# A change to a kernel

A Trainium2 kernel in Tile. Each change is traced through the code before it is run; then its result is given, and at the end why.

## The inputs

From the reference program:

~~~python
kernel_name = 'mk_prb_d1_jaxref_r2_1632b0'
~~~

The reference program's inputs, by name, type and shape:

~~~text
L0_attn_x: float32 [8, 1024, 512]
L0_attn_wq: float32 [512, 16, 32]
L0_attn_wk: float32 [512, 16, 32]
L0_attn_wv: float32 [512, 16, 32]
L0_attn_wo: float32 [512, 512]
L0_attn_omega: float32 [128, 32]
L0_attn_ln1_g: float32 [512]
L0_attn_ln1_b: float32 [512]
L0_attn_w1: float32 [512, 2048]
L0_attn_b1: float32 [2048]
L0_attn_w2: float32 [2048, 512]
L0_attn_b2: float32 [512]
L0_attn_ln2_g: float32 [512]
L0_attn_ln2_b: float32 [512]
L0_ffn_W_r: float32 [512, 512]
L0_ffn_W_k: float32 [512, 512]
L0_ffn_W_v: float32 [512, 512]
L0_ffn_mu_r: float32 [512]
L0_ffn_mu_k: float32 [512]
~~~

## The kernel

This version passes the check below.

~~~python
import heapq
import math
from contextlib import ExitStack
from itertools import islice
import concourse.bass as bass
import concourse.tile as tile
from concourse import mybir
from concourse._compat import with_exitstack
F32 = mybir.dt.float32
F16 = mybir.dt.float16
I32 = mybir.dt.int32
AF = mybir.ActivationFunctionType
ALU = mybir.AluOpType
AX = mybir.AxisListType
PSUM = bass.MemoryType.PSUM
DRAM = bass.MemoryType.DRAM
NB, S, D = 8, 1024, 512
H, HK, M = 16, 32, 128
FF = 2048
NG = 4
BLK = 512
XO = 16
NBK = NB * S // BLK
SX = 4.0
SW = 256.0
SV = 4.0
SU = 16.0
SG = 16.0
SKA = 4.0
KSC = 32.0 ** -0.25
EPSP = 0.375
LNA = math.log(EPSP / (1e-6 * 128.0 ** 0.5))
ZSUM = 2.0 ** 8
BF16 = mybir.dt.bfloat16
QLO = ['p', 'v', 'p', 'v']
BF16 = mybir.dt.bfloat16
NU = NB * 8
KPOOL = {"v", "skk", "e2", "ekh", "ekl", "kvp0", "kvp1", "kvp2", "kvp3", "kvb0", "kvb1", "kvb2", "kvb3",
         "xt", "nbL", "mvL", "mxk", "bik", "nsqk", "kvr", "kvz", "eps"}
CPOOL = {"xb", "mx4", "xs", "df", "xm", "kr", "rsg"}
QPOOL = {"xq", "skq", "eq", "pq", "nm", "rc", "ot", "oT", "mxq", "biq", "nsqq", "zq", "epq", "w1s"}
U2_BUFS = 6
WPOOL = {"v": 4, "q": 1}
LASTF = 10
CM0 = 6
TK = 72.55
TQ = 72.6
TC = 78.8
TM = 81.6
QT = (0.68, 0.77, 0.86, 0.95)
QDT = (0.27, 0.49)
QDF = (0.45, 0.75)
QF = (0.10, 0.30, 0.52, 0.90)
@with_exitstack
def block_kernel(ctx, tc, x, wq, wk, wv, wo, om3, ln1_g, ln1_b, w1, b1, w2, b2,
                 ln2_g, ln2_b, wr, wkk, wvv, mu_r, mu_k, out):
    nc = tc.nc
    dram = ctx.enter_context(tc.tile_pool(name="dram", bufs=1, space=DRAM))
    xn_d = [dram.tile([128, D], F32, name=f"xnd{i}") for i in range(NB * 8)]
    xt_d = [dram.tile([128, 2, 4, BLK], F16, name=f"xtd{i}") for i in range(NBK)]
    w1_d = [dram.tile([128, 2, 4, 128], F16, name=f"w1d{i}") for i in range(16)]
    w2_d = [dram.tile([128, 2, 512], F16, name=f"w2d{i}") for i in range(16)]
    z_d = [dram.tile([128, NG, 2, 4, 33], F16, name=f"zd{i}") for i in range(NB)]
    ep_d = [dram.tile([128, NG, 4, 33], F32, name=f"epd{i}") for i in range(NB)]
    ff_d = [dram.tile([128, D], F32, name=f"ffd{i}") for i in range(NB * 8)]
    pmm = ctx.enter_context(tc.tile_pool(name="pmm", bufs=2, space=PSUM))
    mem = {"n": 0}
    def mmt(shape, name):
        mem["n"] += 1
        if "px" in mem and mem["n"] % 3 == 0:
            return mem["px"].tile(shape, F32, name=name, tag="mm")
        return pmm.tile(shape, F32, name=name, tag="mm")
    wp = ctx.enter_context(tc.tile_pool(name="wA", bufs=1))
    sp = ctx.enter_context(tc.tile_pool(name="spA", bufs=2))
    low = ExitStack()
    early = ExitStack()
    proj = ExitStack()
    last = ExitStack()
    qctx = ExitStack()
    mctx = ExitStack()
    pools = {}
    P = {}
    pin = {"pe": None}
    def open_k():
        pools["wk"] = early.enter_context(tc.tile_pool(name="wK", bufs=1, side="right"))
        pools["k"] = early.enter_context(tc.tile_pool(name="spK", bufs=2, side="right"))
    def open_c():
        pools["wc"] = low.enter_context(tc.tile_pool(name="wC", bufs=1))
        pools["c"] = low.enter_context(tc.tile_pool(name="spC", bufs=2))
    def open_q():
        early.close()
        pools["wq"] = qctx.enter_context(tc.tile_pool(name="wQ", bufs=1, side="right"))
        pools["q"] = qctx.enter_context(tc.tile_pool(name="spQ", bufs=2, side="right"))
    def open_m():
        low.close()
        pools["wm"] = mctx.enter_context(tc.tile_pool(name="wM", bufs=1))
        pools["m"] = mctx.enter_context(tc.tile_pool(name="spM", bufs=2))
    def open_p():
        mem["px"] = proj.enter_context(tc.tile_pool(name="pmx", bufs=1, space=PSUM))
        pac = proj.enter_context(tc.tile_pool(name="pac", bufs=1, space=PSUM))
        ppj = proj.enter_context(tc.tile_pool(name="ppj", bufs=2, space=PSUM, side="right"))
        P["pj"] = (ppj, "pj", [128, 2, 4, 128])
        P["ac"] = (pac, "ac", [128, 512])
        mem["ac"] = pst("kac", "ac")
    def after(ins, name):
        tc.add_manual_dep(
            ins, name, mybir.DependencyInfo(mybir.DependencyClass.NoSync, mybir.DependencyReason.DATA),
            reason="issue order",
        )
    def chained(key, r):
        if key in pin:
            if pin[key]:
                after(r.ins, pin[key])
            pin[key] = r.ins.name
        return r
    def mm(*a, **k):
        return chained("pe", nc.tensor.matmul(*a, **k))
    def mm3(ps, stat, mov, sel_s, sel_m):
        n = 0
        for c in range(4):
            for a, w in ((0, 0), (0, 1), (1, 0)):
                mm(ps, sel_s(stat[a], c), sel_m(mov[w], c), start=(n == 0), stop=(n == 11))
                n += 1
    def tail_banks():
        for key in ("act", "dve", "gps", "spq"):
            pin[key] = None
        proj.close()
        del mem["px"]
        pS = last.enter_context(tc.tile_pool(name="pS", bufs=2, space=PSUM, reuse_waits="tile"))
        P["pj"] = (pS, "pS", [128, 1, 4, 128])
        P["ac"] = (pS, "pS", [128, 512])
        mem["acc"] = mctx.enter_context(
            tc.tile_pool(name="pacc", bufs=4, space=PSUM, side="right", reuse_waits="tile")
        )
    def end_banks():
        last.close()
        mem["pw"] = mctx.enter_context(tc.tile_pool(name="pw", bufs=2, space=PSUM, reuse_waits="tile"))
    def st(shape, dt, name, bufs=2, tag=None):
        tag = tag or name
        pool = pools["k"] if tag in KPOOL else pools["c"] if tag in CPOOL else pools["q"] if tag in QPOOL else sp
        return pool.tile(shape, dt, name=name, tag=tag, bufs=bufs)
    def sm_(shape, dt, name, bufs=2, tag=None):
        return pools["m"].tile(shape, dt, name=name, tag=tag or name, bufs=bufs)
    def pst(name, k):
        pool, tag, shape = P[k]
        return pool.tile(shape, F32, name=name, tag=tag)
    def pac_t(name, n, pat=None, at=None, **kw):
        t = pst(name, "ac")[:, 0:n] if at is None else mem["ac"][:, at:at + n]
        return t.rearrange(pat, **kw) if pat else t
    class Pinned:
        def __init__(self, eng, key):
            self.eng, self.key = eng, key
            pin[key] = None
        def __getattr__(self, nm):
            f = getattr(self.eng, nm)
            return lambda *a, **k: chained(self.key, f(*a, **k))
    dve, act, gps, spq = (
        Pinned(nc.vector, "dve"), Pinned(nc.scalar, "act"), Pinned(nc.gpsimd, "gps"), Pinned(nc.sync, "spq")
    )
    def us(t):
        return t / 15.4
    MM3 = 2.56
    def slot_pe(j):
        q = j + 8
        o = 2 if j % 4 in (1, 2) and 0 < j < 59 else 0
        f = j < 4 * NBK
        return [(0.0, MM3 * f), (2.56, MM3 * f), (5.12, MM3 * (j > 0)), (7.68, 0.6 * (q - 1 < NU)),
                (8.28, MM3 * (q + 1 < NU)), (10.84, MM3 * f), (13.4, 0.6 * (q - 1 < NU)), (14.0, MM3 * o),
                (16.56, MM3 * f), (19.12, 0.22 * (q < NU)), (19.34, MM3 * (j > 0)), (21.9, 0.22 * (q < NU)),
                (22.12, MM3 * f), (24.68, 0.22 * (q < NU)), (24.9, MM3 * f), (27.46, 0.22 * (q < NU))]
    warps = {}
    def warp(j, t):
        while t >= 27.68:
            j, t = j + 1, t - 27.68
        if j not in warps:
            r, tab = 0.0, []
            for a, d in slot_pe(j):
                d = max(d, 0.02)
                tab.append((a, r, d))
                r += d
            warps[j] = tab, r
        tab, ln = warps[j]
        a, r, d = [e for e in tab if e[0] <= t + 1e-6][-1]
        nx = min([e[0] for e in tab if e[0] > t + 1e-6], default=27.68)
        return TM + j + (r + (t - a) / (nx - a) * d) / ln
    def Y(j, t):
        return 0 if j is None else (warp(j, t),)
    def stats(pool, t, mv, tag, bufs=2):
        bst = pool.tile([128, 6], F32, name="bst" + tag, tag="bst" + tag, bufs=bufs)
        dve.bn_stats(bst, t)
        dve.bn_aggr(mv, bst)
    def rsqrt(pool, mv, eps, tag, scale=1.0, bufs=2):
        n = mv.shape[1]
        def sm(nm):
            return pool.tile([128, n], F32, name=nm + tag, tag=nm + tag, bufs=bufs)
        v = sm("va")
        dve.tensor_scalar(v, mv[:, :, 1], eps, None, ALU.add)
        y = sm("rs")
        yi = y.bitcast(I32)
        dve.tensor_scalar(yi, v.bitcast(I32), 1, None, ALU.logical_shift_right)
        dve.tensor_scalar(yi, yi, -1, 0x5F3759DF, ALU.mult, ALU.add)
        w = sm("nw")
        dve.tensor_tensor(w, v, y, ALU.mult)
        dve.tensor_tensor(w, w, y, ALU.mult)
        dve.scalar_tensor_tensor(w, w, -10.0 / 3.0, w, ALU.add, ALU.mult)
        dve.scalar_tensor_tensor(y, w, 5.0, y, ALU.add, ALU.mult)
        kap = -3.0 * scale / 16.0
        dve.scalar_tensor_tensor(w, v, kap * 9.0 / 64.0, y, ALU.mult, ALU.mult)
        dve.tensor_tensor(w, w, y, ALU.mult)
        dve.scalar_tensor_tensor(y, w, -3.0 * kap, y, ALU.add, ALU.mult)
        return y
    def ln_stats(pool, ts, eps, tag, scale=1.0, bufs=2):
        n = len(ts)
        mv = pool.tile([128, n, 2], F32, name="mv" + tag, tag="mv" + tag, bufs=bufs)
        for i, t in enumerate(ts):
            stats(pool, t, mv[:, i, :], tag, bufs)
        y = rsqrt(pool, mv, eps, tag, scale, bufs)
        return [(mv[:, i, 0:1], y[:, i:i + 1]) for i in range(n)]
    ones16 = wp.tile([128, 128], F16)
    gps.memset(ones16, 1.0)
    zmean = wp.tile([128, 128], BF16)
    gps.memset(zmean, 1.0 / ZSUM)
    epsc = wp.tile([128, 1], F32)
    gps.memset(epsc, EPSP)
    lnac = wp.tile([128, 1], F32)
    gps.memset(lnac, LNA)
    oms = wp.tile([96, 128], F16)
    mur = wp.tile([128, 4], F32)
    muk = wp.tile([128, 4], F32)
    def consts():
        o3 = sp.tile([96, 128], F32, tag="e", bufs=4, name="o3")
        spq.dma_start(out=o3, in_=om3)
        omf = sp.tile([96, 128], F16, tag="e", bufs=4, name="omf")
        act.activation(omf, o3, AF.Copy, scale=SU)
        oml = sp.tile([96, 128], F16, tag="e", bufs=4, name="oml")
        dve.scalar_tensor_tensor(oml, o3, SU, omf, ALU.mult, ALU.subtract)
        dve.tensor_copy(oms[0:64, :], omf[0:64, :])
        dve.tensor_copy(oms[64:96, :], oml[64:96, :])
        spq.dma_start(out=mur, in_=mu_r)
        spq.dma_start(out=muk, in_=mu_k)
    W = {}
    WSRC = {"v": wv, "k": wk, "q": wq, "fk": wkk, "fr": wr, "fv": wvv, "o": wo}
    def load_w(nm):
        pool = pools["wk"] if nm in "vk" else wp if nm == "q" else pools["wq"] if nm == "o" else pools["wc"]
        wh = pool.tile([128, 4, 512], F16, name="wh" + nm)
        wl = pool.tile([128, 4, 512], F16, name="wl" + nm)
        W[nm] = (wh, wl)
        n = 4 if nm == "v" else 2
        for c0 in range(0, 4, n):
            sts = []
            for c in range(c0, c0 + n):
                t = sp.tile([128, 512], F32, name="wst", tag="e", bufs=4)
                spq.dma_start(out=t, in_=WSRC[nm][c * 128:(c + 1) * 128, :])
                sts.append(t)
            yield 0.35
            for c, t in zip(range(c0, c0 + n), sts):
                act.activation(wh[:, c, :], t, AF.Copy, scale=SW)
                if nm in WPOOL and c < WPOOL[nm]:
                    act.activation(t, t, AF.Copy, scale=SW)
                    gps.tensor_tensor(wl[:, c, :], t, wh[:, c, :], ALU.subtract)
                else:
                    dve.scalar_tensor_tensor(wl[:, c, :], t, SW, wh[:, c, :], ALU.mult, ALU.subtract)
                yield 0.1
    xblk = {}
    xbt = {}
    xst = {}
    xts = {}
    xmv = {}
    vt = {}
    stk = {}
    kst = {}
    nrm = {}
    qst = {}
    kvp = {}
    kvz = {}
    ots = {}
    zq = {}
    xq = {}
    def Lx(i):
        xt = xts[i] = st([128, D], F32, "xt", 6)
        spq.dma_start(out=xt, in_=x[i * 128:(i + 1) * 128, :])
    def Ls(i):
        n, k = divmod(i, 4)
        if k == 0:
            xmv[n] = st([128, 4, 2], F32, "mvL", 2)
        stats(pools["k"], xts[i], xmv[n][:, k, :], "L")
    def Lr(n):
        mv = xmv[n]
        y = rsqrt(pools["k"], mv, 1e-5, "L", SX)
        nb = st([128, 4], F32, "nbL", 2)
        dve.scalar_tensor_tensor(nb, mv[:, :, 0], -1.0, y, ALU.mult, ALU.mult)
        xst[n] = (nb, y)
    def Ln(b, j):
        blk = j // 4
        i = b * 8 + j
        if j % 4 == 0:
            xb = st([128, 2, 4, XO + BLK], F16, "xb", 3)
            if blk == 0:
                gps.memset(xb[:, :, :, XO - 1:XO], 0.0)
            else:
                gps.tensor_copy(
                    xb[:, :, :, XO - 1:XO], xbt[b, blk - 1][:, :, :, XO + BLK - 1:XO + BLK]
                )
            xbt[b, blk] = xb
            xblk[b, blk] = (xb[:, 0], xb[:, 1])
        xb = xbt[b, blk]
        tt = slice((j % 4) * 128 + XO, (j % 4) * 128 + XO + 128)
        xt = xts.pop(i)
        nb, rs = xst[i // 4]
        act.activation(xt, xt, AF.Identity, bias=nb[:, i % 4:i % 4 + 1], scale=rs[:, i % 4:i % 4 + 1])
        yield us(0.65)
        hl = st([128, 2, D], F16, "u2", U2_BUFS)
        act.copy(hl[:, 0, :], xt)
        yield us(0.75)
        gps.tensor_tensor(hl[:, 1, :], xt, hl[:, 0, :], ALU.subtract)
        yield us(2.6)
        spq.dma_start(
            out=xb[:, :, :, tt], in_=hl.rearrange("p z (c k) -> p (z c) k", c=4), transpose=True
        )
        spq.dma_start(out=xn_d[i], in_=xt)
    def xstore(b, blk):
        spq.dma_start(out=xt_d[b * 2 + blk], in_=xbt[b, blk][:, :, :, XO:XO + BLK])
    def V(b, j):
        xp = xblk[b, j // 4]
        tt = slice((j % 4) * 128 + XO, (j % 4) * 128 + XO + 128)
        ps = mmt([128, 512], "psv")
        mm3(ps, xp, W["v"], lambda t, c: t[:, c, tt], lambda t, c: t[:, c, :])
        p3 = ps.rearrange("p (h k) -> p h k", h=H)
        sc = SV / (SX * SW)
        yield us(2.7)
        v = st([128, H, 65], F16, "v", 7)
        vt[b, j] = v
        gps.memset(v[:, :, 32:33], 1.0)
        act.activation(v[:, :, 0:32], p3, AF.Copy, scale=sc)
        yield us(2.3)
        dve.scalar_tensor_tensor(v[:, :, 33:65], p3, sc, v[:, :, 0:32], ALU.mult, ALU.subtract)
    def Lq(b, u):
        blk = u // NG
        xq[b, blk] = st([128, 2, 4, BLK], F16, "xq", 1)
        spq.dma_start(out=xq[b, blk], in_=xt_d[b * 2 + blk])
    def Lz(b):
        z = st([128, NG, 2, 4, 33], F16, "zq", 2)
        spq.dma_start(out=z, in_=z_d[b])
        ep = st([128, NG, 4, 33], F32, "epq", 2)
        spq.dma_start(out=ep, in_=ep_d[b])
        zq[b] = (z, ep)
    def proj_a(kind, b, u, j=None):
        blk, g = divmod(u, NG)
        ps = mmt([128, 512], "psu")
        gs = slice(g * 128, (g + 1) * 128)
        if kind == "k":
            mov, tsl = xblk[b, blk], slice(XO, XO + BLK)
        else:
            t = xq[b, blk]
            mov, tsl = (t[:, 0], t[:, 1]), slice(0, BLK)
        mm3(ps, W[kind], mov, lambda t, c: t[:, c, gs], lambda t, c: t[:, c, tsl])
        sc = KSC * SU / (SX * SW)
        yield us(2.65) if kind == "k" else Y(j, 10.9)
        u2 = st([128, 2, BLK], F16, "u2", U2_BUFS)
        act.activation(u2[:, 0, :], ps, AF.Copy, scale=sc)
        yield us(1.2) if kind == "k" else Y(j, 11.6)
        dve.scalar_tensor_tensor(u2[:, 1, :], ps, sc, u2[:, 0, :], ALU.mult, ALU.subtract)
        yield us(1.2) if kind == "k" else Y(j, 12.5)
        ud = dram.tile([128, 2, BLK], F16, name="ud", tag="ud" + kind, bufs=8)
        spq.dma_start(out=ud, in_=u2)
        stk[kind, b, u] = ud
        uT = st([128, 2, 4, 128], F16, "u2", U2_BUFS)
        spq.dma_start(out=uT, in_=u2.rearrange("p z (t k) -> p (z t) k", t=4), transpose=True)
        nrm[kind, b, u] = uT
    def norm(kind, b, u, j=None):
        uT = nrm[kind, b, u]
        uu = st([128, 4, 4, 32], F32, "e", 4)
        gps.tensor_tensor(uu.rearrange("p t h k -> p t (h k)"), uT[:, 0], uT[:, 1], ALU.add)
        uu = uu.rearrange("p t h k -> p (t h) k")
        yield us(4.0) if kind == "k" else Y(j, 27.68 + 7.2)
        act.activation(uu, uu, AF.Square, scale=1.0 / SU)
        yield us(5.0) if kind == "k" else Y(j, 27.68 + 9.6)
        sq = st([128, 16], F32, "sq")
        dve.tensor_reduce(sq, uu, AX.X, ALU.add)
        nsq = st([128, 16], F32, "nsq" + kind, 3)
        if kind == "k":
            yield us(1.2)
            act.activation(nsq, sq, AF.Identity, scale=-0.5, bias=lnac)
        else:
            dve.tensor_scalar(nsq, sq, -0.5, LNA, ALU.mult, ALU.add)
        nrm[kind, b, u] = nsq
    def proj_l(kind, b, u):
        ud = stk[kind, b, u]
        sk = st([96, 4, BLK], F16, "sk" + kind, 2)
        for r, z in ((0, 0), (32, 1), (64, 0)):
            spq.dma_start(
                out=sk[r:r + 32, :, :], in_=ud[:, z, :].rearrange("(j k) t -> k j t", j=4)
            )
        stk[kind, b, u] = sk
    def KB(b, u, p):
        sk, nsq = stk["k", b, u], nrm["k", b, u]
        e = st([128, 2, 4, 128], F32, "e2", 2)
        pj = pst("pj", "pj")
        for w in range(2):
            for h in range(4):
                mm(
                    pj[:, w, h, :], sk[:, h, (p * 2 + w) * 128:(p * 2 + w + 1) * 128], oms, start=True, stop=True
                )
        yield us(1.0)
        mx = st([128, 8], F32, "mxk", 4)
        dve.tensor_reduce(mx, pj.rearrange("p w h m -> p (w h) m"), AX.X, ALU.max)
        yield us(1.3)
        bi = st([128, 8], F32, "bik", 4)
        dve.scalar_tensor_tensor(bi, mx, -1.0 / (SU * SU), nsq[:, p * 8:p * 8 + 8], ALU.mult, ALU.add)
        yield us(1.5 if p == 0 else 4.4)
        for w in range(2):
            for h in range(4):
                act.activation(
                    e[:, w, h, :], pj[:, w, h, :], AF.Exp, bias=bi[:, w * 4 + h:w * 4 + h + 1],
                    scale=1.0 / (SU * SU),
                )
            yield us(1.45)
        eh = st([128, 2, 4, 128], F16, "ekh", 3)
        el = st([128, 2, 4, 128], F16, "ekl", 3)
        act.activation(eh, e, AF.Identity, bias=epsc)
        yield us(5.5)
        dve.scalar_tensor_tensor(el, e, EPSP, eh, ALU.add, ALU.subtract)
        kst[b, u, p] = (eh, el)
    def KC(b, u):
        blk, g = divmod(u, NG)
        ac = pac_t("ackv", 260, "p (h k) -> p h k", at=0, h=4)
        for t in range(4):
            eh, el = kst[b, u, t // 2]
            v = vt[b, blk * 4 + t]
            for h in range(4):
                hh = g * 4 + h
                mm(
                    ac[:, h, :], eh[:, t % 2, h, :], v[:, hh, :], start=(t == 0 and h == 0), stop=False,
                    skip_group_check=True,
                )
                mm(
                    ac[:, h, 0:33], el[:, t % 2, h, :], v[:, hh, 0:33], start=False,
                    stop=(t == 3 and h == 3), skip_group_check=True,
                )
        yield us(2.5)
        if blk == 0:
            kp = st([128, 4, 65], F32, f"kvp{g}", 1)
            dve.tensor_copy(kp, ac)
            kvp[b, g] = kp
        else:
            kt = kvp[b, g]
            dve.tensor_tensor(kt, kt, ac, ALU.add)
        if blk:
            zb = st([128, 4], BF16, f"kvb{g}", 1)
            dve.tensor_copy(zb, kt[:, :, 32:33].rearrange("p h o -> p (h o)"))
            yield us(0.9)
            gps.tensor_tensor(kt[:, :, 0:32], kt[:, :, 0:32], kt[:, :, 33:65], ALU.add)
            kvz[b, g] = (kt, zb)
    def KD(b, g):
        kt, zb = kvz[b, g]
        sm = pac_t("acs", 4, at=500)
        mm(sm, zmean, zb, start=True, stop=True)
        yield us(8.6)
        rz = st([128, 4], F32, "kvr", 2)
        dve.reciprocal(rz, sm)
        eng = gps if b < NB - 1 else dve
        if b < NB - 1:
            yield us(0.6)
        kn = kt[:, :, 0:33]
        eng.tensor_tensor(kn, kn, rz[:, :, None].to_broadcast([128, 4, 33]), ALU.mult)
        z = st([128, 2, 4, 33], F16, "kvz", 2)
        eng.tensor_copy(z[:, 0], kn)
        eng.tensor_tensor(z[:, 1], kn, z[:, 0], ALU.subtract)
        kvz[b, g] = z
    def KE(b, g):
        z = kvz[b, g]
        sm = pac_t("acs", 132, "p (h k) -> p h k", at=320, h=4)
        mm(sm, ones16, z[:, 0], start=True, stop=False)
        mm(sm, ones16, z[:, 1], start=False, stop=True)
        yield us(1.3)
        ep = st([128, 4, 33], F32, "eps", 2)
        act.activation(ep, sm, AF.Copy, scale=EPSP)
        yield us(2.5)
        spq.dma_start(out=z_d[b][:, g], in_=z)
        spq.dma_start(out=ep_d[b][:, g], in_=ep)
    mixd = {}
    kact = {}
    rr = {}
    def mix(bk, p, m0, m1):
        def to(share):
            return (m0 + share * (m1 - m0),)
        b, blk = divmod(bk, 2)
        hh, ll = xblk[b, blk]
        mixd.setdefault(bk, {})
        xm = {nm: st([128, 2, BLK], F32, "xm", 2) for nm in "kr"}
        o = XO - 1
        for w in range(2):
            c = p * 2 + w
            xs = st([128, BLK + 1], F32, "xs", 1)
            gps.tensor_tensor(xs, hh[:, c, o:o + BLK + 1], ll[:, c, o:o + BLK + 1], ALU.add)
            yield to(0.07 + 0.36 * w)
            df = st([128, BLK], F32, "df", 1)
            gps.tensor_tensor(df, xs[:, 1:BLK + 1], xs[:, 0:BLK], ALU.subtract)
            for nm, mu, f in (("k", muk, 0.21), ("r", mur, 0.28)):
                yield to(f + 0.36 * w)
                dve.scalar_tensor_tensor(
                    xm[nm][:, w], df, mu[:, c:c + 1], xs[:, 0:BLK], ALU.mult, ALU.add
                )
            yield to(0.36 + 0.36 * w)
        cs = slice(p * 2, p * 2 + 2)
        for nm, f in (("k", 0.81), ("r", 0.97)):
            if p == 0:
                mixd[bk][nm] = st([128, 2, 4, BLK], F16, "mx4", 4)
            m = mixd[bk][nm]
            act.copy(m[:, 0, cs, :], xm[nm])
            yield to(f)
            dve.tensor_tensor(m[:, 1, cs, :], xm[nm], m[:, 0, cs, :], ALU.subtract)
            yield to(f + 0.03)
    def ffn_k(bk, d):
        if d == 0:
            kact[bk] = st([128, 2, 4, BLK], F16, "kx4", 4, "mx4")
        k4 = kact[bk]
        m = mixd[bk]["k"]
        ps = mmt([128, BLK], "psk")
        ds = slice(d * 128, (d + 1) * 128)
        mm3(ps, W["fk"], (m[:, 0], m[:, 1]), lambda t, c: t[:, c, ds], lambda t, c: t[:, c, :])
        yield us(3.2)
        kr = st([128, BLK], F32, "kr", 2)
        act.activation(kr, ps, AF.Relu, scale=SKA ** 0.5 / (SX * SW))
        yield us(0.8)
        act.activation(kr, kr, AF.Square)
        yield us(0.8)
        act.copy(k4[:, 0, d, :], kr)
        yield us(0.8)
        gps.tensor_tensor(k4[:, 1, d, :], kr, k4[:, 0, d, :], ALU.subtract)
    def ffn_r(bk, t):
        m = mixd[bk]["r"]
        ps = mmt([128, 512], "psr")
        tt = slice(t * 128, (t + 1) * 128)
        mm3(ps, (m[:, 0], m[:, 1]), W["fr"], lambda a, c: a[:, c, tt], lambda a, c: a[:, c, :])
        yield us(3.2)
        r = st([128, 512], F32, "rsg", 2)
        act.activation(r, ps, AF.Tanh, scale=0.5 / (SX * SW))
        rr[bk, t] = r
    def ffn_o(bk, t):
        k4 = kact[bk]
        ps = mmt([128, 512], "psf")
        tt = slice(t * 128, (t + 1) * 128)
        mm3(ps, (k4[:, 0], k4[:, 1]), W["fv"], lambda a, c: a[:, c, tt], lambda a, c: a[:, c, :])
        yield us(3.2)
        r = rr[bk, t]
        dve.scalar_tensor_tensor(r, r, 1.0, ps, ALU.add, ALU.mult)
        yield us(4.2)
        spq.dma_start(out=ff_d[bk * 4 + t], in_=r)
    def QB(b, u, t, j=None):
        if t == 0:
            qst[b, u] = []
        p = (19.12, 21.9, 24.68, 27.46)[t]
        sk, nsq = stk["q", b, u], nrm["q", b, u]
        e = st([128, 4, 128], F32, "e", 4)
        pj = pst("pj", "pj")[:, 0]
        for h in range(4):
            mm(pj[:, h, :], sk[:, h, t * 128:(t + 1) * 128], oms, start=True, stop=True)
        yield Y(j, p + 0.3)
        mx = st([128, 4], F32, "mxq", 4)
        dve.tensor_reduce(mx, pj, AX.X, ALU.max)
        yield Y(j, p + 1.05)
        bi = st([128, 4], F32, "biq", 4)
        dve.scalar_tensor_tensor(bi, mx, -1.0 / (SU * SU), nsq[:, t * 4:t * 4 + 4], ALU.mult, ALU.add)
        yield Y(j, p + 1.3)
        for h in range(4):
            act.activation(e[:, h, :], pj[:, h, :], AF.Exp, bias=bi[:, h:h + 1], scale=1.0 / (SU * SU))
        eq = st([128, 2, 4, 128], F16, "eq", 3)
        act.copy(eq[:, 0], e)
        yield Y(j, p + (3.9 if t == 0 else 3.1))
        eng = dve if QLO[t] == "v" else gps
        eng.tensor_tensor(eq[:, 1], e, eq[:, 0], ALU.subtract)
        yield Y(j, p + (5.3 if t == 0 else 4.2))
        pq = st([128, 2, 4, 128], F16, "pq", 4)
        spq.dma_start(out=pq, in_=eq.rearrange("p z h m -> p (z h) m"), transpose=True)
        qst[b, u].append(pq)
    def QD(b, u, p, j=None):
        blk, g = divmod(u, NG)
        zt, et = zq[b]
        z, ep = zt[:, g], et[:, g]
        if p == 0:
            ots[b, u] = st([128, 4, 128], F32, "ot", 2)
        ot = ots[b, u]
        ac = pac_t("acn", 264, "p (w h k) -> p w h k", w=2, h=4)
        for w in range(2):
            pq = qst[b, u][p * 2 + w]
            for h in range(4):
                for a, c in ((0, 0), (0, 1), (1, 0)):
                    mm(
                        ac[:, w, h, :], pq[:, a, h, :], z[:, c, h, :], start=(a + c == 0), stop=(a == 1),
                        skip_group_check=True,
                    )
        yield Y(j, (8.4, 14.05)[p])
        nm = st([128, 2, 4, 33], F32, "nm", 2)
        dve.tensor_tensor(
            nm.rearrange("p w h k -> p w (h k)"),
            ac.rearrange("p w h k -> p w (h k)"),
            ep.rearrange("p h k -> p (h k)")[:, None, :].to_broadcast([128, 2, 132]),
            ALU.add,
        )
        rc = st([128, 8], F32, "rc", 3)
        dve.reciprocal(rc, nm[:, :, :, 32:33].rearrange("p w h o -> p (w h o)"))
        dve.tensor_tensor(
            ot[:, p * 2:p * 2 + 2, :].rearrange("p w (h k) -> p (w h) k", h=4),
            nm[:, :, :, 0:32].rearrange("p w h k -> p (w h) k"),
            rc[:, :, None].to_broadcast([128, 8, 32]),
            ALU.mult,
        )
    def QE(b, u, j=None):
        ot = ots[b, u]
        o2 = st([128, 2, 4, 128], F16, "u2", U2_BUFS)
        act.copy(o2[:, 0], ot)
        yield Y(j, 16.5)
        gps.tensor_tensor(o2[:, 1], ot, o2[:, 0], ALU.subtract)
        yield Y(j, 18.0)
        oT = st([128, 2, 4, 128], F16, "oT", 6)
        spq.dma_start(out=oT, in_=o2.rearrange("p z t k -> p (z t) k"), transpose=True)
        ots[b, u] = (oT[:, 0], oT[:, 1])
    x1T = {}
    x1s = {}
    gel = {}
    accs = {}
    w1t = {}
    cst = {}
    w2t = {}
    def bvec(src, name):
        t = pools["wm"].tile([128, D], F32, name=name, tag=name, bufs=1)
        spq.dma_start(out=t, in_=src[None, :].to_broadcast([128, D]))
        cst[name] = t
    def mlp_consts():
        bvec(ln1_g, "g1")
        bvec(ln1_b, "be1")
        b1t = cst["b1"] = pools["wm"].tile([128, 16], F32, name="b1t")
        spq.dma_start(out=b1t, in_=b1)
        bvec(b2, "bb2")
        w2t[0] = pools["wm"].tile([128, 16, 512], F16, name="w2h")
        w2t[1] = pools["wm"].tile([128, 16, 512], F16, name="w2l")
    def split_mlp(k):
        fc = k // 2
        stg = st([128, 512], F32, "e", 4)
        if k % 2 == 0:
            src = w1[:, fc * 128:(fc + 1) * 128].rearrange("(c p) k -> p c k", p=128)
            dst = w1_d[fc].rearrange("p z c k -> p z (c k)")
            spq.dma_start(out=stg.rearrange("p (c k) -> p c k", c=4), in_=src)
        else:
            dst = w2_d[fc]
            spq.dma_start(out=stg, in_=w2[fc * 128:(fc + 1) * 128, :])
        yield us(4.5)
        hl = st([128, 2, 512], F16, "u2", U2_BUFS)
        act.activation(hl[:, 0], stg, AF.Copy, scale=SW)
        yield us(0.8)
        act.activation(stg, stg, AF.Copy, scale=SW)
        yield us(0.8)
        gps.tensor_tensor(hl[:, 1], stg, hl[:, 0], ALU.subtract)
        yield us(4.0)
        spq.dma_start(out=dst, in_=hl)
    def get_w1(n, fc):
        t = w1t[n, fc] = st([128, 2, 4, 128], F16, "w1s", 4)
        spq.dma_start(out=t, in_=w1_d[fc])
    def load_w2(fc):
        for z in range(2):
            spq.dma_start(out=w2t[z][:, fc, :], in_=w2_d[fc][:, z])
    XSC = SV * SW
    xns = {}
    def Ln2(i):
        xns[i] = sm_([128, D], F32, "xn", 2)
        spq.dma_start(out=xns[i], in_=xn_d[i])
    def O(n, t, tev=None):
        b, blk = divmod(n, 2)
        i = n * 4 + t
        xn = xns.pop(i)
        ps = mmt([128, 512], "pso")
        o4 = [[ots[b, blk * 4 + c][z] for c in range(4)] for z in range(2)]
        mm3(ps, o4, W["o"], lambda a, c: a[c][:, t, :], lambda t, c: t[:, c, :])
        yield 0 if tev is None else (tev,)
        x1 = sm_([128, D], F32, "x1", 11)
        dve.scalar_tensor_tensor(x1, xn, XSC / SX, ps, ALU.mult, ALU.add)
        x1s.setdefault(n, []).append(x1)
    def bstat(key, n, t):
        k = t % 2 if key == "P" else t
        if k == 0:
            xmv[key, n] = pools["m"].tile(
                [128, 2 if key == "P" else 4, 2], F32, name="mv" + key, tag="mv" + key, bufs=2
            )
        stats(pools["m"], x1s[n][t] if key == "P" else fins[n, t], xmv[key, n][:, k, :], key)
    def rstat(key, n, t0):
        mv = xmv[key, n]
        y = rsqrt(pools["m"], mv, 1e-6 * (XSC * XSC if key == "P" else 1.0), key, bufs=2)
        for k in range(mv.shape[1]):
            ms[key, n, t0 + k] = (mv[:, k, 0:1], y[:, k:k + 1])
    ms = {}
    def pre(n, t, ts=None):
        def at_(k):
            return 0 if ts is None else (ts[k],)
        if t == 0:
            x1T[n] = sm_([128, 2, 4, BLK], F16, "x1b", 2)
        tt = slice(t * 128, (t + 1) * 128)
        x1 = x1s[n][t]
        mean, rs = ms["P", n, t]
        dve.scalar_tensor_tensor(x1, x1, mean, cst["g1"], ALU.subtract, ALU.mult)
        yield at_(0)
        dve.scalar_tensor_tensor(x1, x1, rs, cst["be1"], ALU.mult, ALU.add)
        yield at_(1)
        hl = st([128, 2, D], F16, "u2", U2_BUFS)
        act.activation(hl[:, 0, :], x1, AF.Copy, scale=SX)
        yield at_(2)
        dve.scalar_tensor_tensor(hl[:, 1, :], x1, SX, hl[:, 0, :], ALU.mult, ALU.subtract)
        yield at_(3)
        spq.dma_start(
            out=x1T[n][:, :, :, tt], in_=hl.rearrange("p z (c k) -> p (z c) k", c=4), transpose=True
        )
        gps.tensor_tensor(x1, x1, cst["bb2"], ALU.add)
    def mlp1(n, fc):
        j, k = 4 * n + fc // 4, fc % 4
        if "pw" in mem and fc % 2:
            ps = mem["pw"].tile([128, BLK], F32, name="psw1", tag="w1")
        else:
            ps = mmt([128, BLK], "psw0")
        w, xt = w1t[n, fc], x1T[n]
        mm3(ps, (w[:, 0], w[:, 1]), (xt[:, 0], xt[:, 1]), lambda a, c: a[:, c, :], lambda a, c: a[:, c, :])
        yield Y(j, (2.7, 5.3, 13.5, 19.2)[k])
        g = sm_([128, BLK], F32, "g", 2)
        act.activation(g, ps, AF.Gelu, scale=1.0 / (SX * SW), bias=cst["b1"][:, fc:fc + 1])
        yield Y(j, (4.2, 6.0, 15.2, 23.2)[k])
        if n == NBK - 1 and fc >= LASTF:
            gg = st([128, 2, BLK], F16, "gg", 6, "oT")
        else:
            gg = sm_([128, 2, BLK], F16, "gg", 5)
        dve.tensor_scalar(gg[:, 0], g, SG, None, ALU.mult)
        dve.scalar_tensor_tensor(gg[:, 1], g, SG, gg[:, 0], ALU.mult, ALU.subtract)
        gel[n, fc] = gg
    def mlp2(n, fc, ts=range(4)):
        gg = gel[n, fc]
        for t in ts:
            if fc == 0:
                accs[n, t] = mem["acc"].tile([128, 512], F32, name="acc", tag="acc")
            a = accs[n, t]
            tt = slice(t * 128, (t + 1) * 128)
            mm(a, gg[:, 0, tt], w2t[0][:, fc, :], start=(fc == 0), stop=False)
            mm(a, gg[:, 0, tt], w2t[1][:, fc, :], start=False, stop=False)
            mm(a, gg[:, 1, tt], w2t[0][:, fc, :], start=False, stop=(fc == 15))
    fins = {}
    def fin_a(n, t):
        y = x1s[n][t]
        dve.scalar_tensor_tensor(y, accs[n, t], 1.0 / (SG * SW), y, ALU.mult, ALU.add)
        fins[n, t] = y
    def fin_s(n, t):
        (ms["F", n, t],) = ln_stats(pools["m"], [fins[n, t]], 1e-6, "G", bufs=2)
    def fin_b(n, t, ts):
        y = fins[n, t]
        i = n * 4 + t
        f = sm_([128, 512], F32, "xf", 3)
        spq.dma_start(out=f, in_=ff_d[i])
        xi = sm_([128, 512], F32, "xf", 3)
        spq.dma_start(out=xi, in_=x[i * 128:(i + 1) * 128, :])
        yield (ts[0],)
        gps.tensor_tensor(xi, xi, cst["be2"], ALU.add)
        yield (ts[1],)
        dve.scalar_tensor_tensor(xi, f, 0.5 / (SKA * SW), xi, ALU.mult, ALU.add)
        yield (ts[2],)
        mean, rs = ms["F", n, t]
        dve.scalar_tensor_tensor(y, y, mean, cst["g2"], ALU.subtract, ALU.mult)
        yield (ts[3],)
        dve.scalar_tensor_tensor(y, y, rs, xi, ALU.mult, ALU.add)
        yield (ts[4],)
        spq.dma_start(out=out[i * 128:(i + 1) * 128, :], in_=y)
    ev = []
    def at(tau, f, *a):
        ev.append((tau, len(ev), f, a))
    def unpin():
        for key in ("act", "dve", "gps", "spq"):
            pin.pop(key, None)
    def final(n):
        bvec(ln2_g, "g2")
        bvec(ln2_b, "be2")
    open_k()
    open_c()
    open_p()
    at(-8.0, load_w, "v")
    at(-3.2, load_w, "k")
    at(-3.6, consts)
    for nm, tau in (("fk", 1.6), ("fr", 3.2), ("fv", 4.8)):
        at(tau, load_w, nm)
    for i in range(NU):
        b, u = divmod(i, 8)
        at(i - 5 + us(0.5) if i > 5 else -9, Lx, i)
        at(i - 4 + us(4.9) if i > 3 else -7, Ls, i)
        if u % 4 == 0:
            at(i - 1 + us(7.3) if i else -6, Lr, i // 4)
        at(i + us(5.6) if i > 3 else -5 + 0.1 * i, Ln, b, u)
        if u % 4 == 3:
            at(i + 1.5, xstore, b, u // 4)
        at(i + 3 + us(9.45), V, b, u)
        at(i + 4 + us(2.56), proj_a, "k", b, u)
        at(i + 4 + us(10.6), proj_l, "k", b, u)
        at(i + 4 + us(12.6), norm, "k", b, u)
        at(i + 5 + us(9.0), KB, b, u, 0)
        at(i + 5 + us(14.56), KB, b, u, 1)
        at(i + 7 + us(7.7), KC, b, u)
        if u >= 4:
            at(i + 8 + us(2.53), KD, b, u - 4)
            at(i + 9 + us(7.65 if b < NB - 1 else 2.6), KE, b, u - 4)
    GR = [("k", 0), ("k", 1), ("k", 2), ("k", 3), ("r", 0), ("r", 1), ("o", 0), ("o", 1), ("r", 2),
          ("r", 3), ("o", 2), ("o", 3)]
    spots = [c + us(o) for c in range(CM0, CM0 + 72) for o in (0.0, 5.12, 12.0)]
    spots = [t for k, t in enumerate(spots) if k % 9 != 8]
    for bk in range(NBK):
        for k, (nm, a) in enumerate(GR):
            tau = spots[bk * 12 + k]
            if k == 0:
                m0 = max(4 * bk + 3.95, tau - 4.5)
                m1 = max((m0 + tau - 0.3) / 2, tau - 2.4)
                at(m0, mix, bk, 0, m0, m1)
                at(m1, mix, bk, 1, m1, tau - 0.3)
            at(tau, {"k": ffn_k, "r": ffn_r, "o": ffn_o}[nm], bk, a)
    for k in range(32):
        at(12.3 + 1.5 * k, split_mlp, k)
    at(TK, unpin)
    at(TK, open_q)
    at(TQ - 4.95, load_w, "q")
    at(TQ + 2.05, load_w, "o")
    for i in range(NU):
        b, u = divmod(i, 8)
        s, j = TQ + i, i - 9
        if j < 0:
            e = 0.45 if i else 0
            if u % NG == 0:
                at(s + 0.30 - e, Lq, b, u)
            at(s + 0.31 - e, proj_a, "q", b, u)
            at(s + 0.32 - e, proj_l, "q", b, u)
            at(s + 0.96 - e, norm, "q", b, u)
        else:
            if u % NG == 0:
                at(warp(j - 1, 11.0) if j else s - 0.4, Lq, b, u)
            at(warp(j, 8.28), proj_a, "q", b, u, j)
            at(warp(j, 15.6), proj_l, "q", b, u)
            at(warp(j, 18.0), norm, "q", b, u, j)
        if u == 0:
            at(s + 1.05, Lz, b)
        for t in range(4):
            if j + 1 < 0:
                at(s + 1 + QF[t], QB, b, u, t)
            else:
                at(warp(j + 1, (19.12, 21.9, 24.68, 27.46)[t]), QB, b, u, t, j + 1)
        for p in range(2):
            if j + 2 < 0:
                at(s + 2 + QDF[p], QD, b, u, p)
            else:
                at(warp(j + 2, (7.68, 13.4)[p]), QD, b, u, p, j + 2)
        if j + 2 < 0:
            at(s + 2.80, QE, b, u)
        else:
            at(warp(j + 2, 15.4), QE, b, u, j + 2)
    at(TC, open_m)
    at(TC, mlp_consts)
    at(TM - 0.05, tail_banks)
    at(warp(4 * NBK - 5, 0.0) - 0.001, end_banks)
    at(warp(3, 0.0), final, 0)
    for n in range(NBK):
        for t in range(4):
            if n == 0:
                tau = TQ + 6.5 + 0.3 * (t // 2) + 0.01 * (t % 2)
                at(tau - 0.001, Ln2, t)
                at(tau, O, n, t)
                at(TQ + 7.2 + 0.02 * t, bstat, "P", n, t)
                if t % 2:
                    at(TQ + 7.21 + 0.02 * t, rstat, "P", n, t - 1)
                at(TQ + 7.3 + 0.15 * t, pre, n, t)
            else:
                j = 4 * n - 3 + t // 2
                w = t % 2
                at(warp(j, 6.0 + 0.3 * w), Ln2, n * 4 + t)
                at(warp(j, 14.0 + 1.28 * w), O, n, t, warp(j, 15.33 + 1.26 * w))
        j = 4 * n
        if n:
            at(warp(j - 3, 16.0), bstat, "P", n, 0)
            at(warp(j - 3, 17.4), bstat, "P", n, 1)
            at(warp(j - 2, 7.2), rstat, "P", n, 0)
            at(warp(j - 2, 10.4), pre, n, 0, [warp(j - 2, t) for t in (12.4, 14.3, 15.7, 17.5)])
            at(warp(j - 2, 13.1), pre, n, 1, [warp(j - 2, t) for t in (15.9, 16.8, 18.3, 19.3)])
            at(warp(j - 2, 17.6), bstat, "P", n, 2)
            at(warp(j - 2, 20.4), bstat, "P", n, 3)
            at(warp(j - 1, 1.2), rstat, "P", n, 2)
            at(warp(j - 1, 3.4), pre, n, 2, [warp(j - 1, t) for t in (7.0, 7.1, 12.7, 13.3)])
            at(warp(j - 1, 10.4), pre, n, 3, [warp(j - 1, t) for t in (12.1, 12.2, 16.4, 17.6)])
        for fc in range(16):
            s = j + fc // 4
            k = fc % 4
            tau = warp(s, (0.0, 2.56, 10.84, 16.56)[k])
            if n == 0:
                at(tau - 1.0 if fc > 3 else TM - 5.0 + fc, get_w1, n, fc)
                at(tau - 0.8, load_w2, fc)
            else:
                at(warp(s - 1, (2.9, 5.4, 13.8, 19.4)[k]), get_w1, n, fc)
            at(tau, mlp1, n, fc)
            if n == NBK - 1 and fc >= LASTF:
                continue
            at(warp(s, 22.12) if k == 0 else warp(s, 24.9) if k == 1 else warp(s + 1, (5.12, 19.34)[k - 2]),
               mlp2, n, fc)
        if n < NBK - 1:
            for t in range(4):
                at(warp(j + 4, 20.2 + 0.65 * t), fin_a, n, t)
                at(warp(j + 5, (1.3, 7.2, 10.5, 12.7)[t]), bstat, "F", n, t)
            at(warp(j + 5, 20.4), rstat, "F", n, 0)
            for t, c in enumerate((
                (18.0, 24.6, 26.6, 28.9, 29.7, 30.6),
                (30.0, 43.0, 48.2, 49.0, 55.36 + 24.4, 55.36 + 25.5),
                (10.0, 18.0, 20.4, 26.0, 26.7, 28.0),
                (25.6, 27.7, 28.9, 34.9, 38.1, 39.2),
            )):
                w = [min(warp(j + (5, 5, 7, 7)[t], v), TM + 4 * NBK - 0.01 + 0.001 * k) for k, v in enumerate(c)]
                at(w[0], fin_b, n, t, w[1:])
        else:
            for t in range(4):
                e = TM + 4 * n + 4.0 + 0.1 * t
                for fc in range(LASTF, 16):
                    at(e, mlp2, n, fc, (t,))
                at(e, fin_a, n, t)
                at(e, fin_s, n, t)
                at(e, fin_b, n, t, (e,) * 5)
    todo = [(tau, k, f, a) for tau, k, f, a in ev]
    heapq.heapify(todo)
    seq = len(ev)
    while todo:
        tau, k, f, a = heapq.heappop(todo)
        g = f(*a) if callable(f) else f
        if g is not None:
            d = next(g, None)
            if d is not None:
                heapq.heappush(todo, (d[0] if isinstance(d, tuple) else tau + d, seq, g, ()))
                seq += 1
    last.close()
    mctx.close()
    qctx.close()
_INS = [
    "x", "wq", "wk", "wv", "wo", "om3", "ln1_g", "ln1_b", "w1", "b1", "w2", "b2",
    "ln2_g", "ln2_b", "wr", "wkk", "wvv", "mu_r", "mu_k",
]
def kernel(**inputs):
    import numpy as np
    import concourse.bacc as bacc
    from concourse.bass_utils import run_bass_kernel_spmd
    a = {k: np.asarray(v) for k, v in inputs.items()}
    A = lambda n: a["L0_attn_" + n]
    Fn = lambda n: a["L0_ffn_" + n]
    data = {
        "x": A("x").reshape(NB * S, D),
        "wq": A("wq").reshape(D, D),
        "wk": A("wk").reshape(D, D),
        "wv": A("wv").reshape(D, D),
        "wo": A("wo"),
        "om3": np.concatenate([A("omega").T] * 3, axis=0),
        "ln1_g": A("ln1_g"),
        "ln1_b": A("ln1_b"),
        "w1": A("w1"),
        "b1": A("b1").reshape(16, 128).T,
        "w2": A("w2"),
        "b2": A("b2"),
        "ln2_g": A("ln2_g"),
        "ln2_b": A("ln2_b"),
        "wr": Fn("W_r").T,
        "wkk": Fn("W_k").T,
        "wvv": Fn("W_v").T,
        "mu_r": Fn("mu_r").reshape(4, 128).T,
        "mu_k": Fn("mu_k").reshape(4, 128).T,
    }
    nc = bacc.Bacc("TRN2", target_bir_lowering=False, num_devices=1)
    arrays, args = {}, []
    for name in _INS:
        v = np.ascontiguousarray(data[name])
        arrays[f"in_{name}"] = v
        args.append(
            nc.dram_tensor(f"in_{name}", v.shape, mybir.dt.from_np(v.dtype), kind="ExternalInput").ap()
        )
    args.append(nc.dram_tensor("out_0", (NB * S, D), F32, kind="ExternalOutput").ap())
    with tile.TileContext(nc, schedule_with_timeline_sim=True) as tc:
        block_kernel(tc, *args)
    r = run_bass_kernel_spmd(nc, [arrays], core_ids=[0])
    return r.results[0]["out_0"].reshape(NB, S, D)
~~~

## The check

Each version is built for the chip and then run in the instruction-level simulator with its race detector on. The run must end, and the outputs must be finite and agree with the reference within bounds. A version can fail by a data race, a semaphore race, a deadlock, NaN or inf, wrong values, a read of memory that it has not written, or a refusal by the build. The simulator fills memory that was never written with NaN and refuses most reads of bytes that still belong to an earlier tile. Tile gives a tile its slot at its first write; tiles of one tag take their slots in the order in which the code first writes them, while other ready work may be reordered; a deadlock over slots is found when the kernel is built.

## Change 1, to the kernel above

~~~diff
--- before.py
+++ after.py
@@ -802,8 +802,12 @@
             at(i + 9 + us(7.65 if b < NB - 1 else 2.6), KE, b, u - 4)
     GR = [("k", 0), ("k", 1), ("k", 2), ("k", 3), ("r", 0), ("r", 1), ("o", 0), ("o", 1), ("r", 2),
           ("r", 3), ("o", 2), ("o", 3)]
-    spots = [c + us(o) for c in range(CM0, CM0 + 72) for o in (0.0, 5.12, 12.0)]
-    spots = [t for k, t in enumerate(spots) if k % 9 != 8]
+    wide = [TQ + c + o for c in range(6) for o in (0.0, 0.15, 0.35, 0.5, 0.65, 0.8)]
+    wide = [t for t in wide if t < TC - 0.6]
+    spots = [c + us(o) for c in range(CM0, 73) for o in (0.0, 5.12, 12.0)]
+    spots = [t for t in spots if t < TQ - 0.05]
+    n = 12 * NBK - len(wide)
+    spots = [spots[k * len(spots) // n] for k in range(n)] + wide
     for bk in range(NBK):
         for k, (nm, a) in enumerate(GR):
             tau = spots[bk * 12 + k]
~~~

### Trace

1. Hunk by hunk. The `wide` lines build dense times from TQ on. `spots` is cut below TQ - 0.05, resampled to `n` entries and joined with `wide`. Only `tau` for `mix`, `ffn_k`, `ffn_r` and `ffn_o` moves. The tags reached are xb (3 buffers), mx4 (4), xm, xs, df, kr, rsg and PSUM mm. No shape or operand changes.

2. Counts. `wide` keeps t < 78.2: c = 0..4 gives 30 and c = 5 gives 77.6, 77.75, 77.95, 78.1, so 34 in all. n = 192 - 34 = 158. The early list has 67·3 = 201 times, and 72.78 is dropped, leaving 200. Index k·200//158 is strictly rising and ends at 157·200//158 = 198. The total of 192 fits `spots[bk * 12 + k]` for bk = 15, k = 11. The name `n` is reassigned by later loops, and nested functions use their own `n`.

3. Does the last FFN piece run past `open_m`, which closes the wC/spC pools at TC = 78.8? `ffn_o(15, 3)` starts at 78.1, resumes at 78.31 and issues its DMA at 78.58. It is emitted before the close.

4. Pace. The old list advanced 12 kept spots in 4.5 slots. The new one advances 12·200/158 = 15.19 raw spots, about 5.06 slots, while `Ln` still brings a new block every 4. Is each xb still read before its slot is needed again? `xb = st([128, 2, 4, XO + BLK], F16, "xb", 3)` means block bk+3 takes the slot of block bk, and it is first written at i + us(5.6) = 4(bk+3) + 0.36.

5. The last xb reads in `mix` are `gps.tensor_tensor(xs, hh[:, c, ...], ll[:, c, ...], ALU.add)`, for p = 1, w = 1, at m1 + 0.36·(tau - 0.3 - m1).
bk = 0: tau = 6.0, m0 = 3.95, m1 = max(4.825, 3.6), last read about 5.1, against block 3 at 12.36. In time.
bk = 7: index 16800//158 = 106, tau = 41.33, m1 = 38.93, last read 39.69, against 40.36. In time.
bk = 8: index 19200//158 = 121, tau = 46.33, m0 = 41.83, m1 = 43.93, last read 44.69, against block 11 at 44.36. Late.
bk = 9: index 136, tau = 51.33, m1 = 48.93, against block 12 at 48.36. Both reads of p = 1 are late.

6. Did the old list have the same overlap? Its bk = 12 began at raw index 162, tau = 60.0, m1 = 57.6, last read 58.36, before 60.36. No; blocks 13 to 15 have no successor at distance three.

7. What does late emission do for bk = 8? At 44.36 `Ln(5, 4)` emits `gps.tensor_copy(xb[:, :, :, XO - 1:XO], ...)`, the first write of block 11's xb. The three slots hold blocks 8, 9 and 10, so this write needs block 8's release, which depends on all its accessors. One accessor is the xs add at 44.69.

8. Could the scheduler lift that add above the copy? Both go through `gps = Pinned(nc.gpsimd, "gps")`, and `chained` runs `after(r.ins, pin[key])`, tying each GpSimd instruction to its predecessor. `unpin` is only at 72.55. So the add must follow the copy, and the copy must follow the release that awaits the add. That is a closed cycle. The slot is not handed over early, so it is neither a race nor a stale read.

9. Is mx4 sound in the dense part? For bk = 13, index 31200//158 = 197, tau = 71.78. For bk = 14, tau = wide[10] = 74.25, m0 = 69.75, m1 = 71.85, so its k and r tiles are first written near 71.3 to 71.8. The kx4 tile of bk 13 is then first written about 71.99 + 0.10. Four tiles k13, r13, k14, r14 fill the tag, and kx13 needs k13, still read by the `ffn_k(13, 3)` matmuls. With ACT and PE both chained until 72.55, the pressure there looks like a second blockage, but it is later than the xb one.

10. Weighing. Space, operands and pool closing are unchanged or closed. The xb cycle depends only on emission order and chained edges, so it holds on every schedule and should be met first, as a slot deadlock while the kernel is built.

Verdict before the run: it deadlocks (chance of passing: 3 in 100).

### Result

The version deadlocked.

~~~text
DeadlockException: Deadlock detected!
Tile xb_8560 (needed by I-8561, InstTensorCopy from kernel.py::156) is waiting for a slot of tag 'xb' (without tag= or offset=, a tile's tag is its name) of pool 'spC' (bufs=3); all of that tag's slots are held by xb_6093, xb_6889, xb_7754.
If the tiles on a line above must be live at the same time, raise bufs= for their tag or give some of them another tag.
  line 980, in kernel: with tile.TileContext(nc, schedule_with_timeline_sim=True) as tc:
~~~

## Trying a fix

Steps 5 to 8 found it: xb_8560 is block 11's tile, its InstTensorCopy I-8561 the halo copy, and xb_6093, xb_6889 and xb_7754 blocks 8 to 10. Blocks through 12 need the old pace; step 9's mx4 pressure needs later mixes for blocks 14 and 15.

~~~diff
--- before.py
+++ after.py
@@ -808,10 +808,12 @@
     spots = [t for t in spots if t < TQ - 0.05]
     n = 12 * NBK - len(wide)
-    spots = [spots[k * len(spots) // n] for k in range(n)] + wide
+    spots = [
+        spots[k + k // 8 if k < 144 else 162 + (k - 144) * (len(spots) - 163) // (n - 145)] for k in range(n)
+    ] + wide
     for bk in range(NBK):
         for k, (nm, a) in enumerate(GR):
             tau = spots[bk * 12 + k]
             if k == 0:
-                m0 = max(4 * bk + 3.95, tau - 4.5)
+                m0 = max(4 * bk + 3.95, tau - 4.5, spots[bk * 12 - 9] if bk > 13 else 0)
                 m1 = max((m0 + tau - 0.3) / 2, tau - 2.4)
                 at(m0, mix, bk, 0, m0, m1)
~~~

Block 12 starts at 60.0, so its last xb read, 58.36, precedes 60.36; earlier blocks keep their former times. Entries 145 to 157 stretch to raw index 199; 34 remain dense. Mixes 14 and 15 start at 72.75 and 74.75, after the fourth `ffn_k` of the block before, so four mx4 tiles suffice. No space is added. The remaining risk is the short mixes, about 1.2 slots, and PSUM mm pressure in the dense part. Chance of passing: 83 in 100.

The patched version passed the check.

The run confirms both patched lines together in the simulator, not on a chip; it does not show that the `m0` line was needed, since no run tried the `spots` line without it. The patch cures the xb cycle. It gives up the thinning before 60.0. "Blocks through 12 need the old pace" is too strong: for the xb slots, a last read in `mix` before 4·bk + 12.36 suffices. That xb_8560 is block 11's tile and the three holders those of blocks 8 to 10 is likely: the message numbers no blocks.

## Why change 1 failed

A tile that takes a used slot waits for every accessor of the slot's last tile. A reader written after that first write, and tied behind it by `chained` on the same engine, closes a cycle. The slot wait comes from the message, the order edges from the code. Before the change, twelve pieces per 4.5 slots kept each last read ahead of the reusing write.

On a chip. The build stops while the instructions are being ordered, so no program exists and nothing reaches a chip.

The trace in hindsight. The trace's verdict was right, and steps 5, 7 and 8 decided it.
Step 9 is imprecise: block 14's first mx4 copies fall at 69.75 + 0.72·2.1 = 71.26 and 69.75 + 0.84·2.1 = 71.51. Its "ACT and PE both chained until 72.55" misleads about PE: `unpin` drops act, dve, gps and spq, so PE stays chained.
Its mx4 blockage was left as a suspicion and was not reached, because the build stopped earlier. The patched version writes kx13 first, at about 71.64, and k14 only after 72.75.
The results settle that the xb slot cycle is found at build; they do not settle whether the mx4 order alone would have failed.

To carry over. When a change respaces a consumer stage whose instructions are chained per engine, compare, block by block, the last access of each tile with the first write of the tile that reuses its slot, since a slower average pace can pass early blocks and fail a middle one.
